# A change to a kernel

A Trainium2 kernel in raw Bass. Each change is traced through the code before it is run; then its result is given, and at the end why.

## The inputs

From the reference program:

~~~python
kernel_name = 'mk_prb_d1_jaxref_r4_a5c8c1'
~~~

The reference program's inputs, by name, type and shape:

~~~text
L0_attn_x: float32 [8, 1024, 256]
L0_attn_Wq: float32 [256, 1024]
L0_attn_bq: float32 [1024]
L0_attn_Wkv: float32 [256, 256]
L0_attn_bkv: float32 [256]
L0_attn_Wo: float32 [1024, 256]
L0_ffn_W_r: float32 [256, 256]
L0_ffn_W_k: float32 [256, 256]
L0_ffn_W_v: float32 [256, 256]
L0_ffn_mu_r: float32 [256]
L0_ffn_mu_k: float32 [256]
~~~

## The kernel

This version passes the check below. Parts that the changes do not touch are left out, as marked.

~~~python
import concourse.bass as bass
from concourse import mybir
from contextlib import ExitStack
B, T, E = 8, 1024, 256
H, D = 8, 128
P = 128
CT = E // P
CHUNK = 256
TPC = CHUNK // P
NC = T // CHUNK
NT = T // P
PAIRS = H // 2
SUB = P // H
STEPS = NT * H
SCALE = float(D) ** -0.5
EPS = 1e-5
# ... lines 17 to 24 left out
W_LAG = ((9, 8), (10, 6), (8, 5), (6, 4), (7, 1), (7, 7), (8, 7), (8, 12))
# ... lines 26 to 29 left out
ADDED = 4
LEAD = 11
PER = TPC * H
LAST_IT = STEPS + LEAD
WIDE = T // 2 + SUB
# ... lines 35 to 41 stand in the diff
    for r in range(NT):
        at[WO_AT[r]].append(("WO", r // TPC, r % TPC))
    for c in range(NC):
        for i, kind, ahead, p in TURNS[c]:
            at[c * PER + i].append((kind, c + ahead, p))
    return at
FILL = fillers()
START = [("XT", 0, 0), ("KV", 0, 0), ("Q", 0, 0), ("KT", 0, 0)] + [("Q", 0, p) for p in range(1, PAIRS)]
# ... lines 50 to 55 left out
def packed(s):
    return s >= H and s % H < 2
def sign(s):
    return -1.0 if turned(s) else 1.0
def summed_by_dma(s):
    return int(MODE[s // H][s % H // 2]) == 2 and s % 2 == 0
# ... lines 62 to 81 left out
    for it in range(LEAD):
        yield 0, it
    for b in range(B - 1):
        for it in range(LEAD, STEPS):
            yield b, it
        for it in range(LEAD):
            yield b, STEPS + it
            yield b + 1, it
    for it in range(LEAD, LAST_IT):
# ... lines 91 to 96 left out
def absent(b, c):
    return c == NC and b == B - 1
# ... lines 99 to 103 left out
    for b, it in turns():
# ... lines 105 to 109 left out
    last, before = {}, {}
# ... lines 111 to 117 left out
        before[b, u] = last.get(bank)
# ... lines 119 to 125 left out
TURNED = [s for s in range(STEPS) if turned(s)]
SUMMED = [s for s in TURNED if summed_by_dma(s)]
OTHERS = [s for s in TURNED if not summed_by_dma(s)]
WITHIN = [s for s in TURNED if packed(s)]
C_FIRST = [sum(1 for r in range(s) if scaled_by_act(r)) for s in range(STEPS + 1)]
BEFORE = users_before()
def build(nc, x_d, wq_d, wkv_d, wo_d, wr_d, wk_d, wv_d, bq_d, bkv_d, mu_d, pet_d, out_d, park_d):
    F, R = mybir.dt.float32, mybir.dt.float32r
# ... lines 134 to 136 left out
    with ExitStack() as ctx:
        def sb(name, shape, dt=F):
            return ctx.enter_context(nc.sbuf_tensor(name, shape, dt))
        def pb(name, shape):
            return ctx.enter_context(nc.psum_tensor(name, shape, F))
        def sem(name):
            return ctx.enter_context(nc.semaphore(name))
        xt = [sb(f"xt{i}", [P, CT, CHUNK], R) for i in range(2)]
        mh = [sb(f"mh{i}", [P, CT, CHUNK], R) for i in range(2)]
        wv = [sb(f"wv{i}", [P, CT, E], R) for i in range(2)]
        kt = [sb(f"kt{i}", [P, T], R) for i in range(2)]
        pt = [sb(f"pt{i}", [P, 2 + i, 2 * NT * P], R) for i in range(2)]
        wo = [sb(f"wo{i}", [P, H, E], R) for i in range(2)]
        gap = sb("gap", [P, 16])
        wq = [sb(f"wq{i}", [P, CT, H * D], R) for i in range(2)]
        wk = [sb(f"wk{i}", [P, CT, E], R) for i in range(2)]
        wkv = [sb(f"wkv{i}", [P, CT, 2 * D], R) for i in range(2)]
        wr = [sb(f"wr{i}", [P, CT, E], R) for i in range(2)]
        kh = [sb(f"kh{i}", [P, CT, CHUNK], R) for i in range(2)]
        qt = [sb(f"qt{i}", [P, 2, CHUNK // SUB, H, SUB], R) for i in range(2)]
        v = [sb(f"v{i}", [P, NT, D], R) for i in range(2)]
        vs = sb("vs", [P, TPC, D], R)
        vn = sb("vn", [P, NT, D], R)
        ot = [sb(f"ot{i}", [P, H, P], R) for i in range(2)]
        bq = sb("bq", [P, H])
# ... lines 162 to 168 stand in the diff
        xtok = sb("xtok", [P, NC, TPC, E])
        kv = sb("kv", [P, 2, CHUNK])
        stats = sb("stats", [P, TPC, 6])
        mv = sb("mv", [P, TPC, 2])
        rstd = sb("rstd", [P, TPC])
        vare = sb("vare", [P, TPC])
        half = sb("half", [P, TPC])
        xnt = sb("xnt", [P, CT, CHUNK + 1])
        qtmp = sb("qtmp", [P, QTMP, 2, CHUNK])
        mix = sb("mix", [P, CT, CHUNK])
        ka = sb("ka", [P, CT, CHUNK])
        gate = sb("gate", [P, TPC, E])
        xn = sb("xn", [P, TPC, E])
        X = sb("X", [P, 10, T // 2])
# ... lines 183 to 188 left out
        pT = [pb(f"pT{i}", [P, 512]) for i in range(2)]
        pO = pb("pO", [P, 512])
        pG = pb("pG", [P, 512])
# ... lines 192 to 198 stand in the diff
        w_loaded = {name: sem(f"{name}_loaded") for name in NAMES}
        w_hi = {name: sem(f"{name}_hi") for name in NAMES}
        w_lo = {name: sem(f"{name}_lo") for name in NAMES}
# ... lines 202 to 204 left out
        filled = {k: sem(f"filled_{k}") for k in ("XT", "KV", "KT", "Q", "FK", "FR", "FV", "WO")}
        bn_done = sem("bn_done")
        var_ready = sem("var_ready")
        rstd_ready = sem("rstd_ready")
        xn_ready = sem("xn_ready")
        xnt_ready = sem("xnt_ready")
        xnt_zero = sem("xnt_zero")
        last_kept = sem("last_kept")
        xt_ready = sem("xt_ready")
# ... lines 214 to 219 stand in the diff
        added = [sem(f"added{i}") for i in range(ADDED)]
        v_ready = sem("v_ready")
        vs_zero = sem("vs_zero")
        vs_loaded = sem("vs_loaded")
        within_lo = sem("within_lo")
        q_sum = sem("q_sum")
# ... lines 226 to 238 left out
        gated_ready = sem("gated_ready")
        mixed = sem("mixed")
        out_ready = sem("out_ready")
        stored = [sem(f"stored{c}") for c in range(NC)]
        s_filled = sem("s_filled")
# ... lines 244 to 251 left out
        turned_hi = sem("turned_hi")
# ... lines 253 to 281 left out
        def within_no(b, s):
            return b * len(WITHIN) + WITHIN.index(s)
        def turned_no(b, s):
            return b * len(TURNED) + TURNED.index(s)
        def added_no(b, s):
            return b * len(SUMMED) + SUMMED.index(s)
# ... lines 288 to 291 left out
        def pt_of(i, b, s):
            nk = s // H + 1
            runs = "p (t a k c) -> p t a k c" if i or turns_of(s) == 2 else "p (k t a c) -> p t a k c"
            return pt[i][:, pair_no(b, s) % (2 + i), 0:2 * nk * P].rearrange(runs, t=2, a=4, c=32)
        def chunk_no(b, c):
            return 0 if b is None else b * NC + c
        def g_bank(*u):
            k = G_BANK.get(u, 0)
            return pT[k - 3][:, :] if k > 2 else pS[k - 1][:, 1, :] if k else pG[:, :]
        block = ctx.enter_context(nc.Block())
        @block.sync
        def _(sp):
            sp.dma_start(xtok[:, 0, :, :], x_v[0, :, :, :]).then_inc(x_loaded[0], 16)
            def load(name, src):
                sp.dma_start(STAGE[name], src.rearrange("(t p) n -> p t n", p=P)).then_inc(w_loaded[name], 16)
            load("wq0", wq_d[:, 0:H * D // 2])
            load("wq1", wq_d[:, H * D // 2:H * D])
            sp.dma_start(xtok[:, 1, :, :], x_v[1, :, :, :]).then_inc(x_loaded[1], 16)
# ... lines 310 to 316 stand in the diff
                sp.dma_start(STAGE[name], wo_v[:, i * H // 2:(i + 1) * H // 2, :]).then_inc(w_loaded[name], 16)
            for c in range(2, NC):
                sp.dma_start(xtok[:, c, :, :], x_v[c, :, :, :]).then_inc(x_loaded[c], 16)
            def store(b, c, t):
                sp.wait_ge(out_ready, b * NT + c * TPC + t + 1)
                sp.dma_start(out_v[b * NT + c * TPC + t, :, :], xtok[:, c, t, :]).then_inc(stored[c], 16)
            def reload(b, c):
                sp.wait_ge(stored[c], (b + 1) * (16 * TPC))
                sp.dma_start(xtok[:, c, :, :], x_v[b * NC + NC + c, :, :, :]).then_inc(x_loaded[c], 16)
            def park(b, s):
                k, nk = turned_no(b, s), s // H + 1
                sp.wait_ge(turned_ready, k + 1)
                if k >= 4:
                    sp.wait_ge(landed[k % 4], 64 * (k // 4))
                sp.dma_start(park_d[k % 4, :, :, 0:nk * 32],
                             Y[:, k % 2, :, 0:nk, :].rearrange("p a k c -> p a (k c)")).then_inc(parked[k % 2], 16)
            def fetch(b, s):
                k, g, nk = turned_no(b, s), pair_no(b, s), s // H + 1
                sp.wait_ge(parked[k % 2], 16 * (k // 2 + 1))
                if g >= 3:
                    sp.wait_ge(pv_done, g - 2)
                t = s % 2
                for q in range(4):
                    rows = pt[1][32 * q:32 * (q + 1), g % 3, t * nk * P:(t + 1) * nk * P].bitcast(F)
                    sp.dma_start(rows.rearrange("r (a n) -> r a n", a=4),
                                 park_d[k % 4, :, q, 0:nk * 32].rearrange("(a r) n -> r a n", a=4)
                                 ).then_inc(landed[k % 4], 16)
            def stack(b, c):
                n = b * NC + c
                sp.wait_ge(v_ready, n + 1)
                if n:
                    sp.wait_ge(pv_done, (n * TPC - 1) * PAIRS + 1)
                tiles = slice(c * TPC, (c + 1) * TPC)
                sp.wait_ge(v_neg, n + 1)
# ... lines 351 to 357 stand in the diff
                    fetch(b, s)
                if it - V_LAG in TURNED:
# ... lines 360 to 365 left out
            for c in range(NC):
                sp.wait_ge(stored[c], 16 * TPC * B)
        @block.gpsimd
        def _(pool):
# ... lines 370 to 384 left out
            pool.wait_ge(tri_made, 3)
            nc.gpsimd.affine_select(out=steps_of, in_=steps_of, compare_op=ALU.is_gt, fill=0.0,
# ... lines 387 to 392 stand in the diff
                pool.wait_ge(xnt_ready, n + 1)
                nc.gpsimd.tensor_tensor(xt[1][:, :, :], xnt[:, :, 1:CHUNK + 1],
                                        xt[0][:, :, :].bitcast(F), ALU.subtract).then_inc(xt_ready, 1)
            def split_v(n, c):
                pool.wait_ge(v_hi, n + 1)
                tiles = slice(c * TPC, (c + 1) * TPC)
                nc.gpsimd.tensor_tensor(v[1][:, tiles, :], kv[:, 0, :].rearrange("p (t n) -> p t n", t=TPC), v[0][:, tiles, :].bitcast(F),
                                        ALU.subtract).then_inc(v_ready, 1)
            def split_q(n, slot, p, i, count=1):
                pool.wait_ge(q_hi, n * PAIRS + p + 1)
                h = 2 * p + i
                nc.gpsimd.tensor_tensor(qt[1][:, slot, :, h, :],
                                        qtmp[:, p % QTMP, i, :].rearrange("p (t q) -> p t q", q=SUB),
                                        qt[0][:, slot, :, h, :].bitcast(F), ALU.subtract).then_inc(q_ready, count)
            def split_both(n, slot, p):
                pool.wait_ge(q_hi, n * PAIRS + p + 1)
                nc.gpsimd.tensor_tensor(qt[1][:, slot, :, 2 * p:2 * p + 2, :].rearrange("p t i q -> p i t q"),
                                        qtmp[:, p % QTMP, :, :].rearrange("p i (t q) -> p i t q", q=SUB),
                                        qt[0][:, slot, :, 2 * p:2 * p + 2, :].bitcast(F).rearrange("p t i q -> p i t q"),
                                        ALU.subtract).then_inc(q_ready, 2)
            def split_mix(n, which):
                pool.wait_ge(mix_hi, 2 * n + which + 1)
                nc.gpsimd.tensor_tensor(mh[1][:, :, :], mix[:, :, :], mh[0][:, :, :].bitcast(F),
                                        ALU.subtract).then_inc(mix_split, 1)
            def turn(b, it):
                for s in [s for s in TURNED if s + L_LAG[s // H][s % 2] == it]:
                    whole = s // H + 1 - (packed(s) and not summed_by_dma(s))
                    pool.wait_ge(turned_hi, turned_no(b, s) + 1)
# ... lines 421 to 429 stand in the diff
                    if kind == "Q":
                        split_both(chunk_no(b, c), c % 2, p)
                    elif kind == "KT" and c < NC:
                        split_v(chunk_no(b, c), c)
                s = it - 2
                if 0 <= s < STEPS:
# ... lines 436 to 439 left out
                    if packed(s):
# ... lines 441 to 444 left out
                        nc.gpsimd.tensor_scalar(last[:, 1:4, 0:own], last[:, 0:1, 0:own].broadcast_to((P, 3, own)),
                                                rec[:, j:j + 1], sign(s), ALU.mult, ALU.mult).then_inc(normed, 1)
                        pool.wait_ge(normed, b * N_BODY + N_FIRST[s + 1] - 1)
                    elif zeroed(s):
                        nc.gpsimd.memset(x_row(s, w, w + zeroed(s)), 0.0).then_inc(normed, 1)
                    if not scaled_by_act(s):
                        nc.gpsimd.tensor_scalar(x_row(s, 0, w), x_row(s, 0, w), rec[:, j:j + 1], sign(s),
                                                ALU.mult, ALU.mult).then_inc(normed, 1)
                for kind, c, p in FILL[it]:
                    if absent(b, c):
                        continue
                    if kind == "XT":
                        split_xt(chunk_no(b, c))
                c, i = it // PER, it % PER
                if it < STEPS:
                    for m in prepared("inv", b, it):
                        inv_std(m)
                    if i == AT["mixr_out"][c]:
                        split_mix(chunk_no(b, c), 1)
                    if i == AT["ka_out"][c]:
                        pool.wait_ge(ka_hi, b * NC + c + 1)
                        nc.gpsimd.tensor_tensor(kh[1][:, :, :], ka[:, :, :], kh[0][:, :, :].bitcast(F),
                                                ALU.subtract).then_inc(ka_split, 1)
                    if i == AT["mixk_out"][c] and not absent(b, c + 1):
                        split_mix(chunk_no(b, c + 1), 0)
                elif it == STEPS + 8 and not absent(b, NC):
                    split_v(chunk_no(b, NC), 0)
            inv_std(0)
            pool.wait_ge(mu_loaded, 16)
            nc.gpsimd.tensor_scalar(omu[:, :], mu[:, :], -1.0, 1.0, ALU.mult, ALU.add).then_inc(omu_ready, 1)
            pool.wait_ge(w_hi["wq1"], 1)
            nc.gpsimd.tensor_tensor(W["wq1"][1], STAGE["wq1"], W["wq1"][0].bitcast(F), ALU.subtract
                                    ).then_inc(w_lo["wq1"], 1)
            for n in early("inv"):
                inv_std(n)
            pool.wait_ge(w_hi["wk"], 1)
            nc.gpsimd.tensor_tensor(W["wk"][1][:, :, :], STAGE["wk"], W["wk"][0][:, :, :].bitcast(F), ALU.subtract
# ... lines 482 to 484 left out
            for p in range(1, PAIRS):
                split_q(0, 0, p, 1, 2)
            split_v(0, 0)
            for b, it in turns():
                turn(b, it)
# ... lines 490 to 496 stand in the diff
            def weight_hi(name, tiles):
                act.wait_ge(w_loaded[name], 16)
                nc.scalar.copy(W[name][0][:, tiles, :], STAGE[name][:, tiles, :]).then_inc(w_hi[name], 1)
            def xt_out(b, c):
                n = chunk_no(b, c)
                act.wait_ge(filled["XT"], n + 1)
# ... lines 503 to 506 left out
                g = g_bank("XT", c, 0).rearrange("p (t n) -> p t n", t=CT)
                if c % NC:
                    nc.scalar.copy(xnt[:, :, 0:1], xnt[:, :, CHUNK:CHUNK + 1]).then_inc(last_kept, 1)
                high = nc.scalar.copy(xt[0][:, :, :], g)
                if b is None:
                    high.then_inc(xt_first, 1)
                    weight_hi("wq1", slice(0, CT))
                    act.wait_ge(xt_ready, 1)
                if c % NC:
# ... lines 516 to 525 stand in the diff
                    act.wait_ge(vs_loaded, 48 * (chunk_no(b, c) - NC + 1))
                tiles = slice((c % NC) * TPC, (c % NC + 1) * TPC)
                nc.scalar.copy(v[0][:, tiles, :], kv[:, 0, :].rearrange("p (t n) -> p t n", t=TPC)).then_inc(v_hi, 1)
                nc.scalar.activation(vn[:, tiles, :], kv[:, 0, :].rearrange("p (t n) -> p t n", t=TPC), ACT.Copy,
                                     scale=-1.0).then_inc(v_neg, 1)
            def q_out(b, c, p):
                act.wait_ge(q_sum, (chunk_no(b, c) * PAIRS + p) * 2 + 2)
                nc.scalar.copy(qt[0][:, c % 2, :, 2 * p:2 * p + 2, :].rearrange("p t i q -> p i t q"),
                               qtmp[:, p % QTMP, :, :].rearrange("p i (t q) -> p i t q", q=SUB)).then_inc(q_hi, 1)
            def mix_before(n, which):
                if which or n:
                    act.wait_ge(mix_split, 2 * n + which)
                for t in range(CT):
                    m = (1 - which) * CT + t
                    nc.scalar.activation(mix[:, t, :], xnt[:, t, 0:CHUNK], ACT.Copy,
                                         scale=omu[:, m:m + 1]).then_inc(prev_ready, 1)
            def mix_out(n, which):
                if which:
                    act.wait_ge(filled["FK"], n + 1)
                elif n:
                    act.wait_ge(filled["FR"], n)
                act.wait_ge(mix_ready, (2 * n + which + 1) * CT)
                nc.scalar.copy(mh[0][:, :, :], mix[:, :, :]).then_inc(mix_hi, 1)
            def turn(b, it):
                for s in [s for s in TURNED if s + H_LAG[s // H][s % 2] == it]:
                    k = turned_no(b, s)
# ... lines 552 to 554 left out
                    high, raw = [pt_of(i, b, s)[:, s % 2, :, :, :] for i in (0, 1)]
                    nc.scalar.activation(high, raw.bitcast(F), ACT.Copy, scale=-1.0).then_inc(turned_hi, 1)
# ... lines 557 to 565 left out
                if it < STEPS:
                    if i == AT["mixr_prev"][c]:
                        mix_before(chunk_no(b, c), 1)
                    if i == AT["mixr_out"][c]:
                        mix_out(chunk_no(b, c), 1)
                    if i == AT["ka_out"][c]:
                        act.wait_ge(square_ready, b * NC + c + 1)
                        nc.scalar.copy(kh[0][:, :, :], ka[:, :, :]).then_inc(ka_hi, 1)
                    if i == AT["mixk_prev"][c] and not absent(b, c + 1):
                        act.wait_ge(xnt_ready, chunk_no(b, c + 1) + 1)
                        if c == NC - 1:
                            act.wait_ge(xnt_zero, b + 2)
                        mix_before(chunk_no(b, c + 1), 0)
                    if i == AT["mixk_out"][c] and not absent(b, c + 1):
                        mix_out(chunk_no(b, c + 1), 0)
                elif it == STEPS + 8 and not absent(b, NC):
                    act.wait_ge(pv_done, (b + 1) * (STEPS // 2))
                    v_out(b, NC)
                for kind, c, p in FILL[it - 1] if it else []:
                    if absent(b, c):
# ... lines 586 to 588 left out
                    elif kind == "KT" and c < NC:
                        v_out(b, c)
                s = it - C_LAG
                if 0 <= s < STEPS and scaled_by_act(s):
# ... lines 593 to 595 left out
                    nc.scalar.activation(x_row(s, 0, w), x_row(s, 0, w), ACT.Copy, scale=rec[:, j:j + 1]
                                         ).then_inc(scaled, 1)
                for kind, c, p in FILL[it]:
                    if absent(b, c):
# ... lines 600 to 609 stand in the diff
                                             ACT.Relu).then_inc(relu_ready, 1)
                        act.wait_ge(relu_ready, b * NC + c + 1)
                        nc.scalar.activation(ka[:, :, :], ka[:, :, :], ACT.Square).then_inc(square_ready, 1)
                    elif kind == "FR":
                        act.wait_ge(filled["FR"], b * NC + c + 1)
                        if b * NC + c:
                            act.wait_ge(mixed, b * NC + c)
                        nc.scalar.activation(gate[:, :, :], g_bank(kind, c, p).rearrange("p (t n) -> p t n", t=TPC),
                                             ACT.Tanh, scale=0.5).then_inc(tanh_ready, 1)
                first = it - PV_LAG - 1
                if 0 <= first < STEPS and first % 2 == 0:
# ... lines 621 to 623 left out
                    if q0 == 0 and not (b == 0 and pair == 0):
                        act.wait_ge(filled["WO"], b * NT + first // H)
                    nc.scalar.copy(ot[0][:, :, q0:q0 + 2 * SUB].rearrange("p h (t q) -> p t h q", t=2),
                                   pO[:, 0:2 * P].rearrange("p (t h q) -> p t h q", t=2, h=H)).then_inc(o_hi, 1)
                s = it - 1
                if 0 <= s < STEPS:
# ... lines 630 to 632 left out
                    nc.scalar.activation(x_row(s, 0, w), x_row(s, 0, w), ACT.Exp, bias=bias[:, j:j + 1],
                                         scale=-1.0, accum_out=total[:, j:j + 1]).then_inc(exp_done, 1)
# ... lines 635 to 641 left out
            kt_out(None, 0)
# ... lines 643 to 645 left out
            for p in range(1, PAIRS):
# ... lines 647 to 653 left out
        def _(dve):
            def norm_stats(n):
                slot = n % NC
                dve.wait_ge(x_loaded[slot], 16 * (n // NC + 1))
                for t in range(TPC):
                    nc.vector.bn_stats(stats[:, t, :], xtok[:, slot, t, :]).then_inc(bn_done, 1)
                dve.wait_ge(bn_done, n * 2 * TPC + TPC)
                if n:
                    dve.wait_ge(xn_ready, n * TPC)
# ... lines 663 to 701 stand in the diff
                dve.wait_ge(filled["Q"], chunk_no(b, c) * PAIRS + p + 1)
# ... lines 703 to 716 stand in the diff
                dve.wait_ge(prev_ready, n * CT + CT)
                for t in range(CT):
                    m = (1 - which) * CT + t
                    nc.vector.scalar_tensor_tensor(mix[:, t, :], x_now[:, t, :], mu[:, m:m + 1], mix[:, t, :],
                                                   ALU.mult, ALU.add).then_inc(mix_ready, 1)
            nc.vector.memset(vs[96:P, :, :].bitcast(F), 0.0).then_inc(vs_zero, 1)
            norm_stats(0)
            nc.vector.memset(xnt[:, :, 0:1], 0.0).then_inc(xnt_zero, 1)
            def weight_lo(name, tiles, done=1):
                dve.wait_ge(w_hi[name], done)
                nc.vector.tensor_tensor(W[name][1][:, tiles, :], STAGE[name][:, tiles, :],
                                        W[name][0][:, tiles, :].bitcast(F), ALU.subtract).then_inc(w_lo[name], 1)
            def split_first(p):
                dve.wait_ge(q_hi, p + 1)
                nc.vector.tensor_tensor(qt[1][:, 0, :, 2 * p, :],
                                        qtmp[:, p % QTMP, 0, :].rearrange("p (t q) -> p t q", q=SUB),
                                        qt[0][:, 0, :, 2 * p, :].bitcast(F), ALU.subtract).then_inc(q_first, 1)
# ... lines 734 to 738 left out
            dve.wait_ge(xt_first, 1)
            nc.vector.tensor_tensor(xt[1][:, :, :], g_bank("XT", 0, 0).rearrange("p (t n) -> p t n", t=CT),
                                    xt[0][:, :, :].bitcast(F), ALU.subtract).then_inc(xt_ready, 1)
# ... lines 742 to 753 stand in the diff
            q_out(None, 0, 2)
            split_first(1)
            q_out(None, 0, 3)
            split_first(2)
            split_first(3)
            for n in early("apply"):
                norm_apply(n)
            dve.wait_ge(tri_ready, 1)
            def turn(b, it):
# ... lines 763 to 768 left out
                if s in TURNED:
                    nk = s // H + 1
                    k = turned_no(b, s)
# ... lines 772 to 774 left out
                    if k >= 2:
                        dve.wait_ge(parked[k % 2], 16 * (k // 2))
                    nc.vector.transpose(Y[:, k % 2, :, 0:nk, :].rearrange("p a k c -> p k a c"),
# ... lines 778 to 792 stand in the diff
                        dve.wait_ge(t_hi, b * T_BODY + u + 1)
                        high, low = [pt_of(i, b, s)[:, s % 2, :, :, :].rearrange("p a k c -> p k a c") for i in range(2)]
                        whole = nk - (packed(s) and k + nk == s // H + 1)
                        if whole:
                            last = nc.vector.tensor_tensor(low[:, k:k + whole, :, :], high[:, k:k + whole, :, :].bitcast(F),
                                                           pT[u % 2][:, 0:whole * P].rearrange("p (k a c) -> p k a c", a=4, c=32),
                                                           ALU.subtract)
                        if whole < nk:
                            within = high[32:64, s // H, :, :]
                            last = nc.vector.tensor_tensor(within, within.bitcast(F),
                                                           pT[u % 2][32:64, whole * P:nk * P].rearrange("p (a c) -> p a c", a=4),
                                                           ALU.subtract)
                        last.then_inc(t_lo, 1)
                for kind, c, p in FILL[it]:
                    if absent(b, c):
                        continue
                    n = chunk_no(b, c)
                    if kind == "XT":
                        if c == NC:
                            nc.vector.memset(xnt[:, :, 0:1], 0.0).then_inc(xnt_zero, 1)
# ... lines 813 to 829 stand in the diff
                        dve.wait_ge(filled["WO"], b * NT + c * TPC + p + 1)
                        nc.vector.tensor_tensor(xtok[:, c, p, :], g_bank(kind, c, p)[:, 0:E], xtok[:, c, p, :], ALU.add
                                                ).then_inc(out_ready, 1)
                c, i = it // PER, it % PER
                if it < STEPS:
                    n = chunk_no(b, c)
                    for m in prepared("stats", b, it):
                        norm_stats(m)
                    for m in prepared("apply", b, it):
                        norm_apply(m)
                    if i == AT["mixr_dve"][c]:
                        token_mix(n, 1)
                    if i == AT["mixk_dve"][c] and not absent(b, c + 1):
                        token_mix(chunk_no(b, c + 1), 0)
                first = it - PV_LAG - 1
                if 0 <= first < STEPS and first % 2 == 0:
                    pair = first // 2
                    dve.wait_ge(o_hi, b * (STEPS // 2) + pair + 1)
                    q0 = first % H * SUB
                    o_out = [o[:, :, q0:q0 + 2 * SUB].rearrange("p h (t q) -> p t h q", t=2) for o in ot]
                    nc.vector.tensor_tensor(o_out[1], pO[:, 0:2 * P].rearrange("p (t h q) -> p t h q", t=2, h=H),
                                            o_out[0].bitcast(F), ALU.subtract).then_inc(o_lo, 1)
                s = it
                if s < STEPS:
# ... lines 854 to 867 left out
                    dve.wait_ge(s_filled, b * STEPS + s + 1)
                    dve.sem_inc(dve_passed, 1)
# ... lines 870 to 875 stand in the diff
                    name, tiles = LATE[it]
                    weight_lo(name, tiles, len([x for i, x in LATE.items() if i <= it and x[0] == name]))
        @block.tensor
        def _(pe):
# ... lines 880 to 888 left out
            def wait_emptied(b, u):
# ... lines 890 to 893 left out
                if kind == "T":
                    pe.wait_ge(t_lo, b * T_BODY + T_FIRST[c] + p + 1)
                    return
                n = chunk_no(b, c)
                if kind == "XT":
                    pe.wait_ge(xnt_ready, n + 1)
# ... lines 900 to 906 stand in the diff
                    pe.wait_ge(q_sum, (n * PAIRS + p) * 2 + 2)
                elif kind == "FK":
                    pe.wait_ge(relu_ready, n + 1)
# ... lines 910 to 916 stand in the diff
                kind, c, p = u
                out = g_bank(kind, c, p)
                if BEFORE[b, u]:
                    wait_emptied(*BEFORE[b, u])
                n = chunk_no(b, c)
                if kind == "XT":
                    pe.wait_ge(xn_ready, n * TPC + TPC)
                    for ct in range(CT):
                        for t in range(TPC):
                            o = ct * CHUNK + t * P
                            last = nc.tensor.transpose(out[:, o:o + P], xn[:, t, ct * P:(ct + 1) * P], ident[:, :])
                elif kind == "KV":
                    pe.wait_ge(xt_ready, n + 1)
                    for i in range(2):
                        last = product(out[:, i * CHUNK:(i + 1) * CHUNK],
                                       [([w[:, ct, i * D:(i + 1) * D] for w in wkv],
                                         [x[:, ct, :] for x in xt]) for ct in range(CT)])
                elif kind == "KT":
                    pe.wait_ge(kv_ready, 2 * n + 2)
                    for t in range(TPC):
                        last = nc.tensor.transpose(out[:, t * P:(t + 1) * P], kv[:, 1, t * P:(t + 1) * P], ident[:, :])
                elif kind == "Q":
                    pe.wait_ge(xt_ready, n + 1)
                    for i in range(2):
                        h = 2 * p + i
                        last = product(out[:, i * CHUNK:(i + 1) * CHUNK],
                                       [([w[:, ct, h * D:(h + 1) * D] for w in wq],
                                         [x[:, ct, :] for x in xt]) for ct in range(CT)])
                elif kind == "FK":
# ... lines 946 to 962 left out
                elif kind == "WO":
                    pe.wait_ge(o_hi, (b * NT + c * TPC + p + 1) * PAIRS)
                    for i, j in PASSES:
                        if i:
                            pe.wait_ge(o_lo, (b * NT + c * TPC + p + 1) * PAIRS)
# ... lines 968 to 970 left out
                last.then_inc(filled[kind], 1)
            def turn(b, it):
                first_row = b == 0
                s = it - T_LAG
                if 0 <= s < STEPS and not turned(s):
# ... lines 976 to 978 left out
                    for m, (k, nk) in enumerate(t_banks(s)):
                        u = T_FIRST[s] + m
                        if BEFORE[b, ("T", s, m)]:
                            wait_emptied(*BEFORE[b, ("T", s, m)])
# ... lines 983 to 993 left out
                if 0 <= part < STEPS:
# ... lines 995 to 999 left out
                    for n in range(len(work)) if part % 2 else ():
                        k, i, j = work[n]
                        if n == 0:
                            if pair % (PER // 2) == 0:
                                pe.wait_ge(v_ready, b * NC + part // PER + 1)
                                pe.wait_ge(v_neg, b * NC + part // PER + 1)
                            if pair or not first_row:
                                pe.wait_ge(o_lo, b * (STEPS // 2) + pair)
                            for s in (2 * pair + 1, 2 * pair):
                                if turned(s):
                                    pe.wait_ge(turned_hi, turned_no(b, s) + 1)
                                else:
                                    pe.wait_ge(t_hi, b * T_BODY + T_FIRST[s + 1])
                        if n == 2 * plain:
                            for s in (2 * pair + 1, 2 * pair):
                                if turned(s):
                                    if summed_by_dma(s):
                                        pe.wait_ge(added[added_no(b, s) % ADDED], 16 * (added_no(b, s) // ADDED + 1))
# ... lines 1018 to 1021 left out
                        last = nc.tensor.matmul(summed, (vn if j else v[i])[:, k, :],
                                                pt_of(j, b, part)[:, :, :, k, :],
                                                start=n == 0, stop=n == 3 * nk - 1)
                    if part % 2:
                        if packed(2 * pair):
                            pe.wait_ge(vs_loaded, 48 * (b * NC + part // PER + 1))
                            for s in (2 * pair + 1, 2 * pair):
                                if s in WITHIN:
                                    pe.wait_ge(within_lo, within_no(b, s) + 1)
                            last = nc.tensor.matmul(summed, vs[:, part // H % TPC, :],
                                                    pt_of(0, b, part)[:, :, :, nk - 1, :],
# ... lines 1033 to 1035 left out
                if s < STEPS:
                    qi = s // H
                    c = qi // TPC
# ... lines 1039 to 1045 stand in the diff
                    if s >= 2 or not first_row:
                        pe.wait_ge(masked, b * STEPS + s - 1)
                    if s >= SHARED and BEFORE[b, ("S", s, 0)][1][0] != "S":
# ... lines 1049 to 1051 left out
                    for a in range(halves):
                        last = product(pS[s % 2][:, a, 0:wn],
                                       [([q[:, c % 2, s % PER, :, :].rearrange("p h q -> p (h q)")
                                         for q in qt],
                                         [k[:, a * wn:(a + 1) * wn] for k in kt])])
                    last.then_inc(s_filled, 1)
                if ("KT", NC, 0) in FILL[it] and not absent(b, NC):
                    fill(b, ("KT", NC, 0))
# ... lines 1060 to 1073 left out
            for b, it in turns():
                if b == 0 and ("FR", 0, 0) in FILL[it]:
# ... lines 1076 to 1082 left out
def _positions():
    import numpy as np
    pos = np.arange(T, dtype=np.float32)[:, None]
    inv = np.exp(np.float32(-np.log(10000.0)) * np.arange(0, D, 2, dtype=np.float32) / np.float32(D))
# ... lines 1087 to 1119 left out
~~~

## The check

Each version is built for the chip and then run in the instruction-level simulator with its race detector on. The run must end, and the outputs must be finite and agree with the reference within bounds. A version can fail by a data race, a semaphore race, a deadlock, NaN or inf, wrong values, a read of memory that it has not written, or a refusal by the build. The simulator fills memory that was never written with NaN and refuses most reads of bytes that still belong to an earlier tile.

## Change 1, to the kernel above

~~~diff
--- before.py
+++ after.py
@@ -35,7 +35,7 @@
 SHARED = NT // 2 * H
 TURNS = (((0, 'FK', 0, 0), (1, 'XT', 1, 0), (4, 'Q', 1, 0), (5, 'Q', 1, 1), (8, 'FR', 0, 0), (10, 'KV', 1, 0), (12, 'KT', 1, 0), (12, 'Q', 1, 2), (13, 'Q', 1, 3), (14, 'FV', 0, 0)), ((0, 'FK', 0, 0), (2, 'XT', 1, 0), (4, 'FR', 0, 0), (5, 'Q', 1, 0), (6, 'KV', 1, 0), (8, 'Q', 1, 1), (8, 'KT', 1, 0), (11, 'Q', 1, 2), (12, 'FV', 0, 0), (14, 'Q', 1, 3)), ((0, 'FK', 0, 0), (2, 'XT', 1, 0), (4, 'Q', 1, 0), (6, 'KV', 1, 0), (7, 'FR', 0, 0), (8, 'Q', 1, 1), (10, 'Q', 1, 2), (11, 'FV', 0, 0), (12, 'KT', 1, 0), (14, 'Q', 1, 3)), ((0, 'FK', 0, 0), (2, 'XT', 1, 0), (4, 'KV', 1, 0), (5, 'Q', 1, 0), (7, 'Q', 1, 1), (10, 'Q', 1, 2), (11, 'FR', 0, 0), (13, 'FV', 0, 0), (14, 'Q', 1, 3), (15, 'KT', 1, 0)))
 WO_AT = (17, 25, 33, 41, 49, 57, 66, 73)
-AT = {'stats': (-15, -8, -12, -7), 'apply': (-4, 0, 0, 0), 'inv': (-10, -5, -6, -3), 'mixr_prev': (0, 0, 0, 0), 'mixr_dve': (0, 0, 1, 0), 'mixr_out': (2, 1, 4, 1), 'ka_out': (4, 5, 9, 7), 'mixk_prev': (4, 7, 8, 4), 'mixk_dve': (6, 10, 8, 7), 'mixk_out': (9, 14, 11, 12)}
+AT = {'stats': (-15, -8, -12, -7), 'apply': (-4, 0, 0, 0), 'inv': (-10, -5, -6, -3), 'mixr_prev': (0, 0, 0, 0), 'mixr_dve': (0, 0, 1, 0), 'mixr_out': (2, 1, 4, 1), 'ka_out': (4, 5, 9, 7), 'mixk_prev': (4, 7, 8, 4), 'mixk_dve': (6, 10, 8, 7), 'mixk_out': (9, 14, 11, 12), 'pet': (0, 0, 0, 0)}
 HALVES = (1, 7, 6, 9, 8, 5, 1, 7, 6, 9, 8, 5, 1, 7, 6, 9, 8, 5, 1, 7, 4, 9, 1, 5, 8, 7, 1, 9, 4, 6, 5, 8, 0, 2, 4, 6, 0, 8, 4, 2, 0, 6, 4, 8, 0, 2, 4, 6, 0, 8, 4, 2, 0, 6, 4, 8, 0, 2, 4, 6, 0, 8, 4, 2)
 def fillers():
     at = {it: [] for it in range(LAST_IT)}
@@ -162,7 +162,9 @@
         mu = sb("mu", [P, 4])
         omu = sb("omu", [P, 4])
         bkv = sb("bkv", [P, 2])
-        pet = sb("pet", [P, T])
+        pet = sb("pet", [P, CHUNK])
+        kl = sb("kl", [P, CHUNK], R)
+        gap4 = sb("gap4", [P, 2 * CHUNK])
         mask = sb("mask", [P, WIDE], mybir.dt.bfloat16)
         gap2 = sb("gap2", [P, 24])
         ident = sb("ident", [P, P])
@@ -192,7 +194,7 @@
         x_loaded = [sem(f"x_loaded{c}") for c in range(NC)]
         mu_loaded = sem("mu_loaded")
         bkv_loaded = sem("bkv_loaded")
-        pet_loaded = [sem(f"pet{i}_loaded") for i in range(2)]
+        pet_loaded = sem("pet_loaded")
         bq_loaded = sem("bq_loaded")
         omu_ready = sem("omu_ready")
         NAMES = ("wkv", "wq0", "wq1", "wk", "wr", "wv", "wo0", "wo1")
@@ -214,6 +216,7 @@
         kv_ready = sem("kv_ready")
         kt_hi = sem("kt_hi")
         kt_ready = sem("kt_ready")
+        kt_moved = sem("kt_moved")
         v_turned = sem("v_turned")
         v_hi = sem("v_hi")
         v_neg = sem("v_neg")
@@ -310,7 +313,6 @@
             sp.wait_ge(w_loaded["wq1"], 16)
             load("wk", wk_d)
             load("wr", wr_d)
-            sp.dma_start(pet[:, CHUNK:T], pet_d[:, CHUNK:T]).then_inc(pet_loaded[1], 16)
             load("wv", wv_d)
             wo_v = wo_d.rearrange("(t p) n -> p t n", p=P)
             for i, name in enumerate(("wo0", "wo1")):
@@ -351,7 +353,14 @@
                 for q, part in enumerate((v[0], vn, v[1])):
                     sp.dma_start(vs[32 * q:32 * (q + 1), :, :].bitcast(F), part[0:32, tiles, :].bitcast(F)
                                  ).then_inc(vs_loaded, 16)
+            def load_positions(n):
+                sp.wait_ge(kv_ready, 2 * n)
+                sp.wait_ge(q_sum, n * PAIRS * 2)
+                t0 = n % NC * CHUNK
+                sp.dma_start(pet[:, :], pet_d[:, t0:t0 + CHUNK]).then_inc(pet_loaded, 16)
             for b, it in turns():
+                if it < STEPS and it % PER == AT["pet"][it // PER] and not absent(b, it // PER + 1):
+                    load_positions(b * NC + it // PER + 1)
                 if it < STEPS and it % PER == (2 if it >= PER else 11):
                     stack(b, it // PER)
                 for s in [s for s in TURNED if s + F_LAG[s // H][s % 2] == it]:
@@ -387,6 +396,8 @@
                                     base=0, pattern=[[SUB, H], [1, SUB]], channel_multiplier=-1
                                     ).then_inc(tri_made, 1)
             def inv_std(n):
+                pool.wait_ge(bn_done, n * 2 * TPC + 2 * TPC)
+                nc.gpsimd.tensor_scalar(vare[:, :], mv[:, :, 1], EPS, 0.0, ALU.add, ALU.add).then_inc(var_ready, 1)
                 pool.wait_ge(var_ready, n + 1)
                 nc.gpsimd.tensor_tensor(rstd[:, :], vare[:, :], half[:, :], ALU.pow).then_inc(rstd_ready, 1)
             def split_xt(n):
@@ -421,9 +432,13 @@
                     low, high = [pt_of(i, b, s)[:, s % 2, :, 0:whole, :] for i in (1, 0)]
                     if summed_by_dma(s):
                         k = added_no(b, s)
+                        assert not packed(s)
                         pool.dma_start(low.bitcast(F), high.bitcast(F), accum_op=ALU.add).then_inc(added[k % ADDED], 16)
                     else:
                         nc.gpsimd.tensor_tensor(low, low.bitcast(F), high.bitcast(F), ALU.add).then_inc(turned_lo, 1)
+                        if packed(s):
+                            within, raw = [pt_of(i, b, s)[32:64, s % 2, :, s // H, :] for i in (0, 1)]
+                            nc.gpsimd.tensor_tensor(within, raw.bitcast(F), within.bitcast(F), ALU.add).then_inc(within_lo, 1)
                 for kind, c, p in FILL[it - 1] if it else []:
                     if absent(b, c):
                         continue
@@ -490,7 +505,7 @@
         @block.scalar
         def _(act):
             act.dma_start(STAGE["wkv"], wkv_d.rearrange("(t p) n -> p t n", p=P)).then_inc(w_loaded["wkv"], 16)
-            act.dma_start(pet[:, 0:CHUNK], pet_d[:, 0:CHUNK]).then_inc(pet_loaded[0], 16)
+            act.dma_start(pet[:, :], pet_d[:, 0:CHUNK]).then_inc(pet_loaded, 16)
             act.dma_start(bkv[:, :], bkv_d).then_inc(bkv_loaded, 16)
             act.dma_start(mu[:, :], mu_d).then_inc(mu_loaded, 16)
             act.dma_start(bq[:, :], bq_d).then_inc(bq_loaded, 16)
@@ -516,10 +531,17 @@
                     act.wait_ge(last_kept, n - n // NC)
                 nc.scalar.copy(xnt[:, :, 1:CHUNK + 1], g).then_inc(xnt_ready, 1)
             def kt_out(b, c):
-                act.wait_ge(kv_ready, 2 * chunk_no(b, c) + 1)
-                k0 = (c % NC) * CHUNK
-                nc.scalar.activation(kt[0][:, k0:k0 + CHUNK], kv[:, 0, :], ACT.Copy, scale=-1.0
-                                     ).then_inc(kt_hi, 1)
+                n = chunk_no(b, c)
+                act.wait_ge(kv_ready, 2 * n + 1)
+                if c == NC:
+                    act.wait_ge(v_ready, n)
+                high = kv[:, 0, :].bitcast(R) if c == NC else kt[0][:, c * CHUNK:(c + 1) * CHUNK]
+                nc.scalar.activation(high, g_bank("KV", c, 0)[:, 0:CHUNK], ACT.Copy, scale=-1.0).then_inc(kt_hi, 1)
+            def kt_move(b):
+                act.wait_ge(kt_ready, (b + 1) * NC + 1)
+                act.wait_ge(s_filled, (b + 1) * STEPS)
+                nc.scalar.copy(kt[0][:, 0:CHUNK], kv[:, 0, :]).then_inc(kt_moved, 1)
+                nc.scalar.copy(kt[1][:, 0:CHUNK], kl[:, :].bitcast(F)).then_inc(kt_moved, 1)
             def v_out(b, c):
                 act.wait_ge(v_turned, chunk_no(b, c) + 1)
                 if chunk_no(b, c) >= NC:
@@ -600,10 +622,11 @@
                         continue
                     if kind == "XT":
                         xt_out(b, c)
+                    elif kind == "KV":
+                        kt_out(b, c)
                     elif kind == "KT":
                         if c == NC:
-                            act.wait_ge(s_filled, (b + 1) * STEPS)
-                        kt_out(b, c)
+                            kt_move(b)
                     elif kind == "FK":
                         act.wait_ge(filled["FK"], b * NC + c + 1)
                         nc.scalar.activation(ka[:, :, :], g_bank(kind, c, p).rearrange("p (t n) -> p t n", t=CT),
@@ -663,39 +686,41 @@
                 dve.sem_inc(dve_passed, 1)
                 for t in range(TPC):
                     nc.vector.bn_aggr(mv[:, t, :], stats[:, t, :]).then_inc(bn_done, 1)
-                dve.wait_ge(bn_done, n * 2 * TPC + 2 * TPC)
-                nc.vector.tensor_scalar_add(vare[:, :], mv[:, :, 1], EPS).then_inc(var_ready, 1)
             def norm_apply(n):
                 if n:
                     dve.wait_ge(filled["XT"], n)
                 dve.wait_ge(rstd_ready, n + 1)
                 for t in range(TPC):
-                    nc.vector.scalar_tensor_tensor(xn[:, t, :], xtok[:, n % NC, t, :], mv[:, t, 0:1],
-                                                   rstd[:, t:t + 1].broadcast_to((P, E)),
-                                                   ALU.subtract, ALU.mult).then_inc(xn_ready, 1)
+                    nc.vector.tensor_scalar(xn[:, t, :], xtok[:, n % NC, t, :], mv[:, t, 0:1], rstd[:, t:t + 1],
+                                            ALU.subtract, ALU.mult).then_inc(xn_ready, 1)
             def kv_out(b, c):
                 n = chunk_no(b, c)
-                dve.wait_ge(filled["KV"], chunk_no(b, c) + 1)
+                dve.wait_ge(filled["KV"], n + 1)
                 g = g_bank("KV", c, 0)
-                t0 = (c % NC) * CHUNK
-                if n == 1:
-                    dve.wait_ge(pet_loaded[1], 16)
-                if not (b is None):
-                    dve.wait_ge(v_ready, n)
-                    dve.wait_ge(v_neg, n)
+                if b is not None:
                     dve.wait_ge(filled["KT"], n)
-                nc.vector.scalar_tensor_tensor(kv[:, 0, :], g[:, 0:CHUNK], bkv[:, 0:1], pet[:, t0:t0 + CHUNK],
+                dve.wait_ge(pet_loaded, 16 * (n + 1))
+                nc.vector.scalar_tensor_tensor(g[:, 0:CHUNK], g[:, 0:CHUNK], bkv[:, 0:1], pet[:, :],
                                                ALU.add, ALU.add).then_inc(kv_ready, 1)
                 nc.vector.tensor_scalar(kv[:, 1, :], g[:, CHUNK:2 * CHUNK], bkv[:, 1:2], 0.0, ALU.add, ALU.add
                                         ).then_inc(kv_ready, 1)
-            def kt_out(b, c):
-                dve.wait_ge(kt_hi, chunk_no(b, c) + 1)
-                k0 = (c % NC) * CHUNK
-                nc.vector.scalar_tensor_tensor(kt[1][:, k0:k0 + CHUNK], kv[:, 0, :], -1.0,
-                                               kt[0][:, k0:k0 + CHUNK].bitcast(F), ALU.mult, ALU.subtract
-                                               ).then_inc(kt_ready, 1)
-                dve.wait_ge(filled["KT"], chunk_no(b, c) + 1)
-                dve.wait_ge(kt_ready, chunk_no(b, c) + 1)
+            def kt_low(b, c):
+                n = chunk_no(b, c)
+                k0 = c * CHUNK
+                high, low = (kv[:, 0, :], kl[:, :]) if c == NC else [k[:, k0:k0 + CHUNK] for k in kt]
+                dve.wait_ge(kt_hi, n + 1)
+                if c == NC and b:
+                    dve.wait_ge(kt_moved, 2 * b)
+                nc.vector.scalar_tensor_tensor(low, g_bank("KV", c, 0)[:, 0:CHUNK], -1.0, high.bitcast(F),
+                                               ALU.mult, ALU.subtract).then_inc(kt_ready, 1)
+            def value_out(b, c):
+                n = chunk_no(b, c)
+                dve.wait_ge(filled["KT"], n + 1)
+                if b is not None:
+                    dve.wait_ge(v_ready, n)
+                    dve.wait_ge(v_neg, n)
+                if c == NC:
+                    dve.wait_ge(kt_moved, 2 * b + 1)
                 nc.vector.tensor_copy(kv[:, 0, :], g_bank("KT", c, 0)[:, 0:CHUNK]).then_inc(v_turned, 1)
             def q_out(b, c, p):
                 n = chunk_no(b, c)
@@ -703,14 +728,12 @@
                 if n * PAIRS + p >= QTMP:
                     dve.wait_ge(q_ready, 2 * (n * PAIRS + p - QTMP + 1))
                     dve.wait_ge(q_first, min(n * PAIRS + p - QTMP + 1, PAIRS))
-                if n == 1 and p == 0:
-                    dve.wait_ge(pet_loaded[1], 16)
-                t0 = (c % NC) * CHUNK
+                dve.wait_ge(pet_loaded, 16 * (n + 1))
                 for i in range(2):
                     h = 2 * p + i
                     nc.vector.scalar_tensor_tensor(qtmp[:, p % QTMP, i, :],
                                                    g_bank("Q", c, p)[:, i * CHUNK:(i + 1) * CHUNK], bq[:, h:h + 1],
-                                                   pet[:, t0:t0 + CHUNK], ALU.add, ALU.add).then_inc(q_sum, 1)
+                                                   pet[:, :], ALU.add, ALU.add).then_inc(q_sum, 1)
             def token_mix(n, which):
                 n = 2 * n + which
                 x_now = xnt[:, :, 1:CHUNK + 1]
@@ -742,12 +765,12 @@
             weight_lo("wq0", slice(0, CT))
             for n in early("stats"):
                 norm_stats(n)
-            dve.wait_ge(pet_loaded[0], 16)
             dve.wait_ge(bkv_loaded, 16)
             kv_out(None, 0)
             dve.wait_ge(bq_loaded, 16)
             q_out(None, 0, 0)
-            kt_out(None, 0)
+            kt_low(None, 0)
+            value_out(None, 0)
             token_mix(0, 0)
             q_out(None, 0, 1)
             split_first(0)
@@ -778,15 +801,6 @@
                                         x_row(s, 0, nk * P).rearrange("p (k a c) -> p k a c", a=4, c=32)
                                         ).then_inc(turned_ready, 1)
                 s = it - T_LAG
-                for w in [w for w in WITHIN if w + W_LAG[w // H][w % 2] == it]:
-                    within, low = [pt_of(i, b, w)[32:64, w % 2, :, w // H, :] for i in (0, 1)]
-                    if summed_by_dma(w):
-                        k = added_no(b, w)
-                        dve.wait_ge(added[k % ADDED], 16 * (k // ADDED + 1))
-                        nc.vector.tensor_copy(within, low.bitcast(F)).then_inc(within_lo, 1)
-                    else:
-                        dve.wait_ge(turned_hi, turned_no(b, w) + 1)
-                        nc.vector.tensor_tensor(within, low.bitcast(F), within.bitcast(F), ALU.add).then_inc(within_lo, 1)
                 if 0 <= s < STEPS:
                     for m, (k, nk) in enumerate(t_banks(s)):
                         u = T_FIRST[s] + m
@@ -813,17 +827,17 @@
                     elif kind == "KV":
                         kv_out(b, c)
                     elif kind == "KT":
-                        kt_out(b, c)
+                        value_out(b, c)
                     elif kind == "Q":
                         q_out(b, c, p)
                     elif kind == "FV":
                         dve.wait_ge(tanh_ready, n + 1)
                         dve.wait_ge(filled["FV"], n + 1)
-                        nc.vector.scalar_tensor_tensor(gate[:, :, :], gate[:, :, :], 1.0,
-                                                       g_bank(kind, c, p).rearrange("p (t n) -> p t n", t=TPC),
+                        gated = g_bank(kind, c, p).rearrange("p (t n) -> p t n", t=TPC)
+                        nc.vector.scalar_tensor_tensor(gated, gate[:, :, :], 1.0, gated,
                                                        ALU.add, ALU.mult).then_inc(gated_ready, 1)
                         dve.wait_ge(gated_ready, n + 1)
-                        nc.vector.scalar_tensor_tensor(xtok[:, c, :, :], gate[:, :, :], 0.5, xtok[:, c, :, :],
+                        nc.vector.scalar_tensor_tensor(xtok[:, c, :, :], gated, 0.5, xtok[:, c, :, :],
                                                        ALU.mult, ALU.add).then_inc(mixed, 1)
                     elif kind == "WO":
                         dve.wait_ge(mixed, n + 1)
@@ -870,6 +884,9 @@
                     nc.vector.tensor_tensor_reduce(out=o, in0=scores, in1=m, scale=SCALE, scalar=HUGE,
                                                    op0=ALU.add, op1=ALU.min,
                                                    accum_out=bias[:, j:j + 1]).then_inc(masked, 1)
+                for kind, c, p in FILL[it]:
+                    if kind == "KV" and not absent(b, c):
+                        kt_low(b, c)
             for b, it in turns():
                 turn(b, it)
                 if b == 0 and it in LATE:
@@ -900,7 +917,7 @@
                     if b is None:
                         pe.wait_ge(xt_ready, 1)
                 elif kind == "KV":
-                    pe.wait_ge(kv_ready, 2 * n + 2)
+                    pe.wait_ge(kt_ready, n + 1)
                 elif kind == "KT":
                     pe.wait_ge(v_turned, n + 1)
                 elif kind == "Q":
@@ -910,7 +927,7 @@
                 elif kind == "FR":
                     pe.wait_ge(tanh_ready, n + 1)
                 elif kind == "FV":
-                    pe.wait_ge(gated_ready, n + 1)
+                    pe.wait_ge(mixed, n + 1)
                 else:
                     pe.wait_ge(out_ready, b * NT + c * TPC + p + 1)
             def fill(b, u):
@@ -1039,7 +1056,10 @@
                     w = width(s)
                     n = chunk_no(b, c)
                     if s % PER == 0:
-                        pe.wait_ge(kt_ready, n + 1)
+                        if s == 0 and not first_row:
+                            pe.wait_ge(kt_moved, 2 * b)
+                        else:
+                            pe.wait_ge(kt_ready, n + 1)
                         pe.wait_ge(q_ready, n * H + H)
                         if first_row and s == 0:
                             pe.wait_ge(q_first, PAIRS)
~~~

### Trace

1. Hunks in order.
   - `AT` gains `'pet': (0, 0, 0, 0)`.
   - `pet` shrinks to [P, 256]; `kl` (R) and `gap4` are added.
   - `pet_loaded` becomes one semaphore; `kt_moved` is new.
   - SP drops the long `pet` load and gains `load_positions`.
   - Pool's `inv_std` computes `vare`. Pool's `turn` gains the `within` add and an assert.
   - ACT loads `pet` chunk 0. ACT `kt_out` now reads the KV PSUM bank, and `kt_move` is new.
   - ACT calls `kt_out` at KV and `kt_move` at KT of chunk NC.
   - DVE loses the `vare` op. `norm_apply` becomes `tensor_scalar`, and `kv_out` works in place in PSUM.
   - DVE's `kt_out` splits into `kt_low` and `value_out`. `q_out` reads the small `pet`, and the `within` block goes.
   - FV gates in PSUM. `kt_low` runs at the end of a DVE turn.
   - PE's empties become `kt_ready` for KV and `mixed` for FV. Step s=0 of later batches waits on `kt_moved`.

2. Space. Old `pet` is 4096 bytes per partition. The new sum is 1024 + 1024 + 2048 = 4096, so nothing grows.

3. Can `pet` be overwritten while it is read? `load_positions(n)` waits `kv_ready >= 2n` and `q_sum >= 8n`. For n=1 that is 2 and 8: KV and all four Q pairs of chunk 0. For n=4 it is 8 and 32, with t0=0. Readers wait `pet_loaded >= 16*(n+1)`. Load n+1 cannot issue before chunk n's readers finish, and those needed load n's full 16, so two loads never share the count. ACT's first load and SP's second are ordered the same way. The iterations agree: the load is at i=0, and the first KV or Q of the next chunk is at i=4 or i=5. Closed.

4. Does `vare` on Pool race? `inv_std(n)` waits `bn_done >= 4n+4`, writes `vare`, waits `var_ready >= n+1`, then runs pow. The next `bn_aggr` is behind `xn_ready >= n*TPC`, which follows `norm_apply(n-1)` and its `rstd_ready` wait. So `mv` and `vare` are each finished with before the next write. The removed DVE wait on `bn_done` also guarded `mv` for `norm_apply`; `rstd_ready` now covers it transitively. The two pointer scalars in `tensor_scalar` are both fp32, so they share a dtype, as the Trainium skill's Vector scalar page requires. Closed.

5. The `within` add on Pool. It reads pt[1][32:64] and the same high block after `turned_hi`; the whole-tile add stops short of that block because `whole` drops one k for packed s. PE waits on `within_lo` for each member of a pair that is in `WITHIN`, so their order inside the pair is harmless. The assert depends on `MODE`, which is left out, and no printed line makes it fire.

6. `kt_move`, chunk NC, b=0. `kt_out` waits `v_ready >= 4` before writing kv[:,0]. `kt_low` writes `kl`. `kt_move` waits `kt_ready >= 5` and `s_filled >= 64`, then makes two copies. `value_out` waits `kt_moved >= 1` before overwriting kv[:,0]; PE at b=1, s=0 waits `kt_moved >= 2`. The next `kl` write waits 2b. For a cycle at it=63: PE's S(63) needs `masked` 63, that is step s=62, which DVE did one turn earlier; so ACT's wait is met and DVE's `value_out` is freed. The last batch is skipped by `absent`. Closed.

7. FV. `gated` is PSUM with a single PSUM tensor input per instruction; `gate` is SBUF. `gated_ready` separates the two DVE ops, and PE refills after `mixed >= n+1`. Closed.

8. The KV bank. `kv_out` issues two DVE instructions on `g = g_bank("KV", c, 0)`:
   - the first writes `g[:, 0:CHUNK]` and raises `kv_ready` to 2n+1;
   - the second reads `g[:, CHUNK:2 * CHUNK]` and raises it to 2n+2.

   512 fp32 columns are 2048 bytes, so both halves lie in one bank.

   ACT `kt_out` does `act.wait_ge(kv_ready, 2 * n + 1)` and then reads `g_bank("KV", c, 0)[:, 0:CHUNK]`. For n=0 the wait is 1; for n=1 it is 3; for n=16 it is 33. Each is met after the first DVE op only.

9. Question: does anything hold ACT until the second DVE read ends? For c below NC, `kt_out` has only that wait. For c == NC the added `v_ready >= n` concerns chunk n-1 and says nothing about this second read. The DVE op between waits for nothing: `tensor_scalar` follows at once, while ACT is released by the first op's completion. Before the change the same value 2n+1 guarded kv[:,0] in SBUF, where a half was enough; the source has moved to PSUM and the value has stayed.

10. Is that overlap a fault, since the columns differ and both accesses are reads? The Trainium skill's PSUM page states that two different engines on one bank and quadrant at once collide, ScalarE-read with VectorE-read included, and at disjoint columns. Both accesses cover all 128 partitions, so all four quadrants match. The older code separates such readers: `xt_out` places `act.wait_ge(xt_ready, 1)` before its second read of the XT bank, after DVE's read of the same bank. Here no wait does that.

11. Remaining places. `kt_low` waits `kt_hi`, so ACT has finished before DVE reads the bank again. PE's refill waits `kt_ready >= n+1`, behind all three earlier accesses. `value_out` reads the KT bank alone. Bank assignments in `G_BANK` are left out, so a PE wait made later by `kt_ready` cannot be checked against START's order; no KV shares an iteration with another filler in `TURNS` or `WO_AT` (10, 22, 38, 52).

12. Weighing. Buffers, counts and the chunk-NC move close. The one open access is ACT's read of the KV bank beside DVE's second read, present in every chunk from the first, and nothing orders them. The forecast is a PSUM bank conflict at the first KV; the remaining doubt is whether the detector treats two reads as one.

Verdict before the run: it fails with a data race (chance of passing: 36 in 100).

### Result

The version failed with a data race.

~~~text
PsumBankConflict: PSUM bank conflict (core 0): Activation READ(pS0) and the earlier DVE READ(pS0) both use PSUM bank 1, partitions 0-31, and nothing orders them: the earlier instruction is DVE instruction #18 and engine Activation is only synchronized with DVE instructions through #17.
Prior Instruction I-10086 : DVE TensorScalarPtr out=[dt.float32@kv_set+256:[[512, 128], [1, 256]]] in=[dt.float32@pS0_set+768:[[1024, 128], [1, 256]], dt.float32@bkv_set+1:[[2, 128], [1, 1]], 0] op0=AluOpType.add reverse0=False op1=AluOpType.add reverse1=False apply_transpose=False is_tensor_scalar_addr=False is_scalar_tensor_tensor=False is_tensor_tensor_scan=False negate_second_output=False  update:S[kv_ready]++1
Current Instruction I-5575 : ACT Activation wait:S[kv_ready]>=1 out=[dt.float32r@kt0_set:[[1024, 128], [1, 256]]] in=[dt.float32@pS0_set+512:[[1024, 128], [1, 256]], 0, -1, 0] func=ActivationFunctionType.Copy  update:S[kt_hi]++1
~~~

## Trying a fix

Steps 8 to 10 found it. The message's DVE #18 is the `kv[:, 1, :]` `tensor_scalar`, which takes `kv_ready` to 2; ACT's wait for 1 covers only #17. `kt_out`, which the change pointed at the PSUM bank, must wait for both increments.

~~~diff
--- before.py
+++ after.py
@@ -533,5 +533,5 @@
             def kt_out(b, c):
                 n = chunk_no(b, c)
-                act.wait_ge(kv_ready, 2 * n + 1)
+                act.wait_ge(kv_ready, 2 * n + 2)
                 if c == NC:
                     act.wait_ge(v_ready, n)
~~~

The second `kv_ready` increment completes DVE's last read of the bank before `kt_low`, so ACT now reads alone, in every chunk and also at c == NC. Both increments come from one `kv_out` call with no wait on ACT between them, so no cycle is added, and `kt_low` holds the next chunk's increments behind `kt_hi`. No space changes. The doubt is a later fault hidden by this early stop, chiefly in the left-out bank order or the new `kt_ready` waits. Chance of passing: 82 in 100.

The patched version failed with a data race.

~~~text
RaceCondition: Serialization hazard (Pool instruction with Q7 core 2 reading SBUF partitions 32-47 then Pool instruction with Q7 core 0 reading SBUF partitions 32-47): the earlier instruction is Pool instruction #132 and engine Pool is only synchronized with Pool instructions through #124 when the current instruction issues; two Q7 cores both reading, or both writing, the same 16 SBUF partitions at the same time can corrupt data and hang the Pool engine (seen on trn2 hardware). Make the Pool engine wait for the earlier instruction's completion before it issues the current one.
Earlier instruction:
I-2521 :  PL TensorTensor wait:S[turned_hi]>=7 out=[dt.float32r@pt1_set+2048:[[6144, 128], [160, 4], [1, 128]]] in=[dt.float32@pt1_set+2048:[[6144, 128], [160, 4], [1, 128]], dt.float32@pt0_set:[[4096, 128], [32, 4], [256, 4], [1, 32]]] op=AluOpType.add  update:S[turned_lo]++1
Current instruction:
[cut]
~~~

### A second try, on top of the first

The bank conflict is gone and a fault it hid now shows. #132 is the whole-tile add on `turned_lo`: it starts at partition 0, so core 2 reads 32-47. The current instruction is cut. Core 0 on 32-47 means an operand that starts at 32, which among printed Pool instructions fits only the change's `within` add, `pt_of(i, b, s)[32:64, ...]`. Nothing waits between the two, and queue order does not hold the cores together. The same slip lies behind it: the next Pool instruction spans all partitions while cores 0 and 1 may still be on 32-63. A repair keeps the add on Pool and makes Pool wait on both sides. Lists record what has been issued, because `L_LAG` is left out and issue order may differ from `OTHERS` or `WITHIN` order.

~~~diff
--- before.py
+++ after.py
@@ -426,4 +426,5 @@
                 nc.gpsimd.tensor_tensor(mh[1][:, :, :], mix[:, :, :], mh[0][:, :, :].bitcast(F),
                                         ALU.subtract).then_inc(mix_split, 1)
+            lows, withins = [], []
             def turn(b, it):
                 for s in [s for s in TURNED if s + L_LAG[s // H][s % 2] == it]:
@@ -437,7 +438,11 @@
                     else:
                         nc.gpsimd.tensor_tensor(low, low.bitcast(F), high.bitcast(F), ALU.add).then_inc(turned_lo, 1)
+                        lows.append(s)
                         if packed(s):
                             within, raw = [pt_of(i, b, s)[32:64, s % 2, :, s // H, :] for i in (0, 1)]
+                            pool.wait_ge(turned_lo, len(lows))
                             nc.gpsimd.tensor_tensor(within, raw.bitcast(F), within.bitcast(F), ALU.add).then_inc(within_lo, 1)
+                            withins.append(s)
+                            pool.wait_ge(within_lo, len(withins))
                 for kind, c, p in FILL[it - 1] if it else []:
                     if absent(b, c):
~~~

Every core has finished #132, and by queue order all earlier Pool work, before the `within` add starts; the second wait holds whatever follows. Both waits count Pool's own earlier increments, so they cannot close a cycle, and no semaphore or space is added. The counts assume that no left-out line raises `turned_lo` or `within_lo`, which is likely. A further fault in the parts of the change not yet reached by the run remains possible. Chance of passing: 80 in 100.

The patched version passed the check.

The run confirms both cures together: ACT's later start and Pool's waits around the `within` add. The patched version was not run on a chip. The wait on `within_lo` was not tested alone; the code asks for it, since whole-width Pool work follows. Both patches cure by real order and keep the change. They give up the overlap of ACT's copy with DVE's second read, and of Pool's cores around the `within` add. That no left-out line raises `turned_lo` or `within_lo` stays a guess.

## Why change 1 failed

Two rules decide the case. The PSUM page of the Trainium skill keeps two engines out of one bank and quadrant at once, two reads and disjoint columns included. Before the change ACT's `kt_out` read `kv[:, 0, :]` in SBUF, where waiting for the first DVE op was enough.

The second rule is the message's own: two Q7 cores must not read, or write, the same 16 partitions at once, and Pool must wait for the earlier instruction. Cores are counted from the operand's start partition, so an operand that starts at 32 gives partitions 32-47 to core 0, while one that starts at 0 gives them to core 2. Before the change the `within` add ran on DVE, which has no such split.

On a chip. The skill page reports `PSUM_COLLISION` and wrong data for colliding readers if the accesses overlap, and the Pool message reports the hazard as seen on trn2 hardware. Neither version was run there.

The trace in hindsight. The forecast named the first fault rightly, and steps 8 to 10 decided it. It missed a second one.

Step 5 looks at which bytes the Pool `within` add touches and when PE waits, and finds its order harmless. It does not count Q7 cores: the slice `[32:64, ...]` shifts them against the whole-tile add just before it, so the second race was still open. Step 12's "The one open access" is therefore false.

Step 6 is false in "S(63) needs `masked` 63, that is step s=62". The code waits `b * STEPS + s - 1`, which is 62 for b=0, s=63, the count reached at s=61, two turns earlier. Its conclusion that no cycle forms stands.

Step 12's doubt, whether two reads count as a conflict, is settled by the first message. Step 5 left the assert to the unprinted `MODE`; the kernel reached the simulator, so it did not fire. Step 11's `G_BANK` order rests on left-out lines; the patched version's pass shows no fault there.

To carry over. When an operand moves from SBUF to a PSUM bank, recheck each semaphore value that guarded it: the reader must now be ordered, before or after, against every other engine's access to that bank and quadrant, reads of other columns included. When work on a slice of partitions moves to Pool, count the Q7 cores from the slice's start partition. Make Pool wait for completion between it and every Pool instruction, earlier or later, in which a different core reads the same 16 partitions that it reads, or writes the same 16 that it writes.
